# Image block: gated inverted bottleneck, shift convolution and two feed-forward layers

A Trainium2 kernel in raw Bass, and a series of changes to it. Each change is traced through the code, then its result is given.

The kernel takes 32 images of 96 channels by 56 x 56 positions through the layers named above, and each engine runs a static list of steps that `timetable` sorts by time, with several images in flight. Named semaphores order the engines; a step waits for counts computed from its image and, where it has one, its tile of seven rows. In the shift convolution, ACT writes `conv1` results into the padded buffer `G`, Pool zeroes the pads, and ACT applies a Gelu in place. Each tile of `G` is then copied in shifted forms, channels 32 to 63 unshifted, into one of two `SH` buffers, and PE's `combo` matmuls read that buffer. Pool also computes the group-norm roots (`root`) and the sums of `norm_a`.

## The inputs

The reference program's inputs, by name, type and shape:

~~~text
x: float32 [32, 96, 56, 56]
L0_conv_w_exp: float32 [576, 96]
L0_conv_g1: float32 [576]
L0_conv_b1: float32 [576]
L0_conv_m1: float32 [576]
L0_conv_v1: float32 [576]
L0_conv_w_dw: float32 [576, 1, 3, 3]
L0_conv_g2: float32 [576]
L0_conv_b2: float32 [576]
L0_conv_m2: float32 [576]
L0_conv_v2: float32 [576]
L0_conv_w_se1: float32 [24, 576]
L0_conv_b_se1: float32 [24]
L0_conv_w_se2: float32 [576, 24]
L0_conv_b_se2: float32 [576]
L0_conv_w_proj: float32 [96, 576]
L0_conv_g3: float32 [96]
L0_conv_b3: float32 [96]
L0_conv_m3: float32 [96]
L0_conv_v3: float32 [96]
L0_ffn_W1: float32 [384, 96]
L0_ffn_b1: float32 [384]
L0_ffn_W2: float32 [96, 384]
L0_ffn_b2: float32 [96]
L1_conv_w1: float32 [96, 96]
L1_conv_b1: float32 [96]
L1_conv_w21: float32 [96, 96]
L1_conv_b21: float32 [96]
L1_conv_w22: float32 [96, 96]
L1_conv_b22: float32 [96]
L1_conv_w3: float32 [96, 96]
L1_conv_b3: float32 [96]
L1_conv_gn1_w: float32 [96]
L1_conv_gn1_b: float32 [96]
L1_conv_gn2_w: float32 [96]
L1_conv_gn2_b: float32 [96]
L1_ffn_W1: float32 [384, 96]
L1_ffn_b1: float32 [384]
L1_ffn_W2: float32 [96, 384]
L1_ffn_b2: float32 [96]
~~~

## The kernel

This version passes the check below. Parts that the changes do not touch are left out, as marked.

~~~python
import math
import concourse.bass as bass
from concourse import mybir
fp32, fp16, fp8, i32 = mybir.dt.float32, mybir.dt.float16, mybir.dt.float8e5, mybir.dt.int32
ALU = mybir.AluOpType
ACT = mybir.ActivationFunctionType
NIMG, C, HH, WW = 32, 96, 56, 56
NPOS = HH * WW
ROWS = 7
NT = HH // ROWS
TW = ROWS * WW
MID, SEH = 576, 24
NCH = MID // 128
CW = MID - NCH * 128
NCK = NCH + 1
NDV = NCH - 1
AHEAD = 2
PH = 4
UNITS, SLOTS = 4, 4
NGL = (MID - NDV * 128) // 32
NGR = NGL + SLOTS
PW = WW + 2
TAPS = 9
HALF = HH // 2
NTH = HALF // ROWS
QH = HALF // PH
EROWS = QH + 1
XROWS = PH * (2 * QH + 1)
HID, NHC = 4 * C, 4 * C // 128
GP = WW + 1
GLEN = (HH + 2) * GP + 2
SW = ROWS * GP
VR, VW = 32, NPOS // 32
VT = VR // NT
QUAD = 32
SEEDS, NEWT = 3, 7
RSQRT_SEED = float(0x5F3759DF - 2 * (1 << 23) - (1 << 31))
ROOT_K = math.sqrt(0.75)
EPS_BN, EPS_LNC, EPS_LNT, EPS_GN = 1e-3, 1e-6, 1e-5, 1e-5
EPS_B = (EPS_LNT, EPS_LNC, EPS_LNT)
RING = 3
XSLOTS = 4
SPLIT = 4
NQ = C // 32
PERIOD = 10000
TIMES = {
# ... lines 47 to 59 left out
    "PE": {
# ... lines 61 to 75 left out
        "combo": (25049, 25250, 25338, 25449, 25630, 25658, 26191, 26548),
        "fold": (25227, 25423, 25604, 25665, 25763, 26227, 26593, 26600), "gn 1": (26917,), "gn_var 1": (27225,),
        "gn_weights": (27375,), "conv3": (27378, 27414, 27440, 27643, 28877, 29493, 29821, 30003),
        "center 2": (27572, 27700, 28742, 29328, 29560, 29838, 30301, 30621),
# ... lines 80 to 104 left out
    "DVE": {
        "rstd_a": (5379,), "norm_a": (5750, 5783, 6037, 6665, 6805, 7192, 7448, 7467),
        "dw 0 1": (8931, 9250, 9378, 9380, 9911, 10004, 10285, 10345, 10570),
        "dw 1 0": (9967, 10641, 11226, 11396, 13006, 13054, 13350, 13776, 14218),
# ... lines 109 to 111 left out
        "x1": (17957, 18116, 18310, 18328, 18458, 18625, 18753, 19009), "rstd 0": (19545,),
        "norm 0": (20281, 20321, 20407, 20612, 20789, 21026, 21302, 21310),
        "quant 0": (20370, 20629, 20768, 21027, 21270, 21395, 21587, 21905),
        "add 0": (20902, 21269, 21356, 21592, 21598, 21998, 22190, 22224), "rstd 1": (22708,),
        "norm 1": (23009, 23030, 23184, 23291, 23516, 23682, 23880, 24044),
        "stats": (23185, 23560, 23652, 23979, 24003, 24347, 24378, 24415), "gn 0": (24545,), "gn_spread 0": (24611,),
        "gn_var 0": (24631,), "gn_affine 0": (24714,),
        "sum": (26334, 26420, 26461, 26795, 26859, 26884, 26969, 26989), "gn 1": (27026,), "gn_spread 1": (27049,),
        "gn_var 1": (27054,), "gn_affine 1": (27225,), "gn_weights": (27268,),
        "x2": (27296, 27468, 27956, 28269, 29355, 29412, 29912, 29951), "rstd 2": (30724,),
        "norm 2": (31501, 31920, 32631, 32993, 34325, 34510, 34782, 34817),
        "quant 1": (32453, 32978, 33053, 33134, 34573, 35096, 35301, 35471),
        "add 1": (33577, 34219, 34634, 35263, 35576, 36014, 37287, 37362),
    },
    "POOL": {
        "norm_a": (7380, 7563, 10331, 12320, 12554, 12760, 13721, 14241), "gn 0": (24932,), "root 0": (25640,),
        "root 1": (28036,),
    },
}
LEAD = {
    1: ("load_x", "reload_x", "center_a", "var_a", "rstd_a", "fetch_a", "norm_a", "save_s", "expand 0", "expand 1", "dw 0 1"),
    0: ("expand 2", "dw 1 0", "dw 1 1", "dw 2 0", "dw 2 1", "silu2 0", "silu2 1", "silu2 2", "texp 0", "texp 1",
        "texp 2", "texp 3", "tconv 0", "tconv 1", "tconv 2", "tconv 3", "se1", "se2", "se3", "fetch_s", "proj", "x1", "center 0", "var 0",
        "rstd 0"),
    -2: ("fetch 2", "norm 2", "up 1", "quant 1", "down 1", "add 1", "store"),
}
WHOLE = ("rstd_a", "rstd", "se1", "se2", "se3", "gn", "gn_spread", "gn_var", "gn_affine", "gn_weights", "root")
USES_RING = ("center_a", "center", "expand", "texp", "tconv", "se1", "se2", "proj", "down", "fold")
def lead_of(family):
    return next((lead for lead, families in LEAD.items() if family in families), -1)
def timetable():
    plan = {engine: [] for engine in TIMES}
    for engine, families in TIMES.items():
        for family, times in families.items():
            name, *index = family.split()
            for t, time in enumerate(times):
                step = (name, *map(int, index)) if name in WHOLE else (name, *map(int, index), t)
                plan[engine] += [(PERIOD * m + time, m - lead_of(family), step) for m in range(NIMG)]
        plan[engine].sort()
    return plan
def with_banks():
# ... lines 153 to 156 left out
    free = {bank: bank - PERIOD * NIMG for bank in range(RING)}
    sums = {}
    bank_of = {}
    out = {"PE": []}
    for _, i, step in plan["PE"]:
        bank = prev = None
        if step[0] in USES_RING:
            bank = min(free, key=lambda b: free[b])
            prev = last[bank]
            last[bank] = (step, i)
            reader = ("x1", step[1]) if step[0] == "proj" else step
            bank_of[i, reader] = bank
            free[bank] = read_at[i, reader]
        elif step[0] in ("var", "var_a") and step[-1] == 0:
            which = "sums_a" if step[0] == "var_a" or step[1] == 0 else "sums_b"
            prev = sums.get(which)
            sums[which] = (step, i)
        out["PE"].append((i, step, bank, prev))
    for engine in ("SP", "ACT", "DVE", "POOL"):
        out[engine] = [(i, step, bank_of.get((i, step)), None) for _, i, step in plan[engine]]
    return out
def program(nc, x, w, out, s_dram, var_dram):
    sb = nc.alloc_sbuf_tensor
    XFULL = [sb(f"x{n}", [128, NPOS], fp32) for n in range(2)]
    X = [buf[0:C, :] for buf in XFULL]
    XL = [sb(f"x_in{n}", [128, TW], fp32) for n in range(XSLOTS)]
    XCA = sb("xc_a", [128, XROWS * WW], fp32)
    Hm = [sb(f"mid{n}", [128, PW * PW], fp32) for n in range(2)]
    ACC0 = [sb(f"conv0_{n}", [128, HALF * WW], fp32) for n in range(2)]
    ACC = [None] + [sb(f"conv{k}", [128, NPOS], fp32) for k in range(1, NCH)]
    ACC4 = sb("conv4", [128, HALF * WW], fp32)
    EB = sb("phases", [128, SLOTS, EROWS * PW], fp32)
    FB = sb("phases_on", [128, SLOTS, QH * PW], fp32)
    SQA = [sb(f"sq_a{n}", [128, TW], fp32) for n in range(2)]
    RAFULL = [sb(f"r_a{n}", [128, TW], fp32) for n in range(2)]
    RA = [buf[0:C, :] for buf in RAFULL]
    XN8 = [sb(f"xn8_{n}", [128, TW], fp8) for n in range(2)]
    XC0 = sb("xc_0", [C, NPOS], fp32)
    GFULL = sb("g", [128, GLEN], fp32)
    G = GFULL[0:C, :]
    XCB = G[:, 0:NPOS]
    SHFULL = sb("shifted", [128, 2 * 4 * SW], fp32)
    SH = [SHFULL[:, n * 4 * SW:(n + 1) * 4 * SW].rearrange("p (u n) -> p u n", u=4) for n in range(2)]
    XC2 = SHFULL[0:C, 0:NPOS]
    n16, n8 = NHC * TW, NHC * TW // 2
    HB = sb("hidden", [128, n16 + n8], fp32)
# ... lines 203 to 205 left out
    Q8 = [hidden8[:, n, :, :] for n in range(2)]
    T0 = sb("gelus", [128, NQ * TW], fp32)
    T = [buf[:, 0:NQ * TW].rearrange("p (m n) -> p m n", m=NQ) for buf in (T0, HB)]
    Y2 = [sb(f"ffn_out{n}", [C, TW], fp16) for n in range(2)]
    SQB = [sb(f"sq_b{n}", [128, TW], fp32) for n in range(2)]
    RB = [sb(f"r_b{n}", [C, TW], fp32) for n in range(2)]
    WEXP = sb("w_exp", [128, MID], fp32)
    BN = sb("bn", [128, 4, NCK], fp32)
    SCB = sb("bn_affine", [128, 2, NCK], fp32)
    WDW = sb("w_dw", [128, NDV, TAPS], fp32)
    BSE2 = sb("b_se2", [128, NCK], fp32)
    WP = sb("w_proj", [128, NCK + 1, C], fp32)
    WPS = sb("w_proj_gated", [128, NCK + 1, C], fp32)
# ... lines 219 to 224 left out
    TWZ = sb("w_toeplitz", [128, NGR * 3 * 2, 32], fp32)
    CEN = sb("centering", [128, C], fp32)
    MEAN = sb("mean_w", [C, C], fp32)
    ROW = sb("row_select", [128, VR - 1 + QUAD], fp32)
    WL1 = sb("w_l1", [128, 2, C], fp32)
    VL1 = sb("v_l1", [C, 8], fp32)
    WC = sb("w_combo", [128, 2, C], fp32)
    FOLD = sb("fold", [128, 32], fp32)
# ... lines 233 to 237 left out
    SUMS = sb("pool_sums", [128, 2 * NDV - 1 + PH * UNITS], fp32)
    GATE = sb("gate", [128, 3, NCK], fp32)
    V, Y, TMP = ({th: RAFULL[n][C:C + VR, j * VW:(j + 1) * VW] for n, th in enumerate("ab")} for j in range(3))
    HALVED = sb("minus_half", [C, 1], fp32)
    ST = sb("bn_stats", [C, NT, 6], fp32)
    GN = sb("gn_small", [C, 12], fp32)
    AG_M, AG_V, MU, DV, EV, GV, GY, GT, GA, GC, GM, B3C = range(12)
    ring = [nc.alloc_psum_tensor(f"bank{n}", [128, 512], fp32) for n in range(RING)]
    small_a, small_b = (nc.alloc_psum_tensor(f"sums_{th}", [128, 512], fp32) for th in "ab")
    PB = nc.alloc_psum_tensor("b_banks", [128, 3, 512], fp32)
    VPS = {"a": small_a[C:C + VR, 0:VW], "c": small_a[C:C + VR, 128:128 + VW], "b": small_b[C:C + VR, 0:VW]}
    GNP = small_b[0:C, 400:404]
    names = """rows_cleared weights_loaded w1_loadable w1_centred late_loaded constants_ready setup_dve setup_pool
        centered_a squared_a varsummed_a seed_a rstd_a rstd_stored_a normed_a xplus_a
        expanded activated1 convolved0 convolved1 activated2 t_expanded t_activated t_copied t_convolved t_activated2
        se_matmul se_scalar se_vector projected layer0_done
        centered_c squared_c varsummed_c seed_c rstd_c rstd_stored_c
        centered_b squared_b varsummed_b seed_b rstd_b rstd_stored_b normed_b normed_f
        up_done up_evacuated biased quantised down_done down_evacuated down_biased ffn_added
        conv1_done conv1_evacuated stats_done gn_vector gn_matmul gn_rstd gn_affine g_padded gelu1_done
        combos_done gelus_done folded z_stored w3_scaled conv3_done conv3_added""".split()
    sem = {n: nc.alloc_semaphore(n) for n in names}
    rstd_loaded = {th: [nc.alloc_semaphore(f"rstd_loaded_{th}{n}") for n in range(2)] for th in "ab"}
    x_loaded = [nc.alloc_semaphore(f"x_loaded{n}") for n in range(XSLOTS)]
    s_stored = [nc.alloc_semaphore(f"s_stored{n}") for n in range(XSLOTS)]
    s_loaded = [nc.alloc_semaphore(f"s_loaded{n}") for n in range(2)]
    shifted = [nc.alloc_semaphore(f"shifted{n}") for n in range(2)]
    stored = [nc.alloc_semaphore(f"stored{t}") for t in range(NT)]
    N_EXP = NDV * NT - (NTH - 1)
    N_TE, N_TC = UNITS * SLOTS, UNITS * PH
    N_COPY = 2 * SLOTS
    N_DW = [(NDV - 1) * TAPS, NDV * TAPS]
    N_S2 = 2 * NDV - 1
    N_SHIFT = 5
    GN_V, GN_P = 5, 3
    def at(count):
        return max(count, 0)
    def ffn(f, image):
        return NT * (min(2 * image + 2, 2 * NIMG - 1) if f else max(2 * image - 1, 0))
    fetches = [(frame - (L == 2), L, t) for frame in range(NIMG + 1)
               for L, tiles in ((0, range(NT)), (2, range(SPLIT)), (1, range(NT)), (2, range(SPLIT, NT)))
               for t in tiles if 0 <= frame - (L == 2) < NIMG]
    fetch_of = {fetch: n for n, fetch in enumerate(fetches)}
    def tile(buf, t, p=C):
        return buf[0:p, t * TW:(t + 1) * TW]
    def conv(k, h):
        return ACC[k][:, h * HALF * WW:(h + 1) * HALF * WW] if k else ACC0[h][:, :]
    def expanded_tiles(image, k, t):
        return N_EXP * image + NT * k + t + 1 - (NTH - 1)
    def taps(image, k, h):
        return N_DW[h] * image + TAPS * (k if h else k - 1)
    def xc_tile(t, p=C):
        return XCA[0:p, WW + t * TW:WW + (t + 1) * TW]
    def xc_phase(s, h):
        return XCA[:, :].rearrange("p (q s w) -> p s q w", s=PH, w=WW)[:, s, QH * h:QH * h + EROWS, :]
    def slot_of(u, p):
        return (NGL + p, 0) if u == 0 else (p, u - 1) if u < UNITS - 1 else (SLOTS + p % 2, p // 2)
    def channel_of(group):
        return NDV * 128 + 32 * group if group < NGL else 32 * (group - NGL)
    def phase_rows(buf, p, q, c):
        return buf[:, p, :].rearrange("p (q w) -> p q w", w=PW)[:, 0:q, c:c + WW]
    def conv_rows(u, r):
        half = conv(0, 0) if u == 0 else conv(NDV, u - 1) if u < UNITS - 1 else ACC4[:, :]
        return half.rearrange("p (q r w) -> p r q w", r=PH, w=WW)[:, r, :, :]
    def mid_rows(n, r, rows, c=1):
        return Hm[n][:, :].rearrange("p (h w) -> p h w", w=PW)[:, r:r + rows, c:c + WW]
    def g_rows(r, rows):
        a = (r + 1) * GP + 1
        return G[:, a:a + rows * GP].rearrange("p (h w) -> p h w", w=GP)[:, :, 0:WW]
    def g_pads():
        return G[:, 2 * GP:2 * GP + HH * GP].rearrange("p (h w) -> p h w", w=GP)[:, :, 0:1]
    def col(c):
        return GN[:, c:c + 1]
    def rows(ap):
        return ap.rearrange("p (h w) -> p h w", w=WW)
    def wait_sums(pe, prev):
        if prev is None:
            return
        (name, *a), i = prev
        if name == "var_a":
            pe.wait_ge(sem["seed_a"], at(2 * (i + 1) + 1))
        elif a[0] == 0:
            pe.wait_ge(sem["seed_c"], at(2 * i + 1))
        else:
            pe.wait_ge(sem["seed_b"], at(2 * (2 * (i - 1) + a[0] - 1) + 1))
    def wait_bank(pe, prev):
# ... lines 324 to 338 left out
        elif name == "down":
            pe.wait_ge(sem["down_evacuated"], at(ffn(a[0], i - 1 - a[0]) + a[1] + 1))
        elif name == "fold":
            pe.wait_ge(sem["z_stored"], at(NT * (i - 1) + a[0] + 1))
# ... lines 343 to 349 left out
        def after(n):
            nc.vector.wait_ge(sem[s], at(base + n))
# ... lines 352 to 369 left out
    def vector_seed(y, v, s, base):
        nc.vector.wait_ge(sem[s], at(base + 1))
        nc.vector.tensor_scalar(y.bitcast(i32), v.bitcast(i32), -0.5, RSQRT_SEED, ALU.mult, ALU.add)\
            .then_inc(sem[s], 1)
    def sync_steps(sp):
        def rstd_out(th, row, bufs, count):
            sp.wait_ge(sem[f"rstd_{th}"], at(NEWT * count))
            dram = var_dram[row]
            sp.dma_start(dram.rearrange("(r c) -> r c", r=VR), Y[bufs]).then_inc(sem[f"rstd_stored_{th}"], 16)
        def rstd_in(th, row, t, stored_rows, buf):
            if t == 0:
                sp.wait_ge(sem[f"rstd_stored_{th}"], at(16 * stored_rows))
            sp.dma_start(buf[:, :], var_dram[row][t * TW:(t + 1) * TW].partition_broadcast(C))\
                .then_inc(rstd_loaded["a" if th == "a" else "b"][t % 2], 16)
        for i, (name, *arg), _, _ in plan["SP"]:
            a, b, e, n, parity = i, i - 1, i - 2, i + 1, i % 2
            XA, XB = X[parity], X[1 - parity]
# ... lines 387 to 411 left out
            elif name == "rstd":
                L = arg[0]
                if L == 0:
                    sp.wait_ge(sem["normed_f"], at(ffn(0, a - 1) + NT if a else 0))
                    rstd_out("c", "c", "a", a + 1)
                elif L == 1:
                    sp.wait_ge(sem["normed_b"], at(NT * b))
                    rstd_out("b", "b", "b", 2 * b + 1)
                else:
                    sp.wait_ge(sem["normed_f"], at(ffn(1, b - 1) + NT if b else 0))
                    rstd_out("b", "d", "b", 2 * b + 2)
            elif name == "fetch":
# ... lines 424 to 426 left out
                if turn >= 2:
# ... lines 428 to 430 left out
                    else:
                        sp.wait_ge(sem["normed_f"], at(ffn(by // 2, last) + u + 1))
                if L == 0:
                    rstd_in("c", "c", t, m + 1, RB[t % 2])
                else:
                    rstd_in("b", "d" if L == 2 else "b", t, 2 * m + L, RB[t % 2])
            elif name == "texp":
                u, p = arg
                sp.wait_ge(sem["t_activated"], at(N_TE * a + SLOTS * u + p + 1))
                sp.dma_start(FB[0:64, p, :], EB[64:128, p, 0:QH * PW]).then_inc(sem["t_copied"], 16)
                sp.dma_start(FB[64:128, p, :], EB[0:64, p, PW:EROWS * PW]).then_inc(sem["t_copied"], 16)
            elif name == "shift":
                t = arg[0]
                if t == 0:
                    sp.wait_ge(sem["g_padded"], at(3 * (b + 1)))
                sp.wait_ge(sem["gelu1_done"], at(NT // 2 * b + min((ROWS * t + ROWS) // (2 * ROWS) + 1, NT // 2)))
                sp.wait_ge(sem["combos_done"], at(NQ * (NT * b + t - 1)))
                if t == 0 and b:
                    sp.wait_ge(sem["normed_f"], at(ffn(1, b - 1) + NT))
                a0 = (ROWS * t + 1) * GP + 1
                buf = SH[t % 2]
                sp.dma_start(buf[32:64, :, :], G[32:64, a0:a0 + SW].unsqueeze(1).to_broadcast([32, 4, SW]))\
                    .then_inc(shifted[t % 2], 16)
                for g, d in ((0, -1), (2, 1)):
                    sp.dma_start(buf[32 * g:32 * g + 32, 0, :], G[32 * g:32 * g + 32, a0 - d:a0 - d + SW])\
                        .then_inc(shifted[t % 2], 16)
                    src = bass.AP(tensor=GFULL, offset=32 * g * GLEN + a0 - d * GP - d,
                                  ap=[[GLEN, 32], [d, 3], [1, SW]])
                    sp.dma_start(buf[32 * g:32 * g + 32, 1:4, :], src).then_inc(shifted[t % 2], 16)
            elif name == "fetch_s":
                t = arg[0]
                sp.wait_ge(s_stored[t % XSLOTS], at(16 * (NT // XSLOTS * a + t // XSLOTS + 1)))
                if t == 0 and has_next:
                    sp.wait_ge(sem["normed_a"], at(NT * (n + 1)))
                load_s(sp, a, t)
            elif name == "store":
                t = arg[0]
                sp.wait_ge(sem["ffn_added"], at(ffn(1, e) + t + 1))
                sp.dma_start(out[e, :, t * TW:(t + 1) * TW], tile(XA, t)).then_inc(stored[t], 16)
    def load_x(sp, n, t):
        sp.dma_start(XL[t % XSLOTS][0:C, :], x[n, :, t * TW:(t + 1) * TW]).then_inc(x_loaded[t % XSLOTS], 16)
    def store_s(sp, n, t):
        sp.wait_ge(sem["xplus_a"], at(NT * n + t + 1))
        sp.dma_start(s_dram[n, :, t * TW:(t + 1) * TW], XL[t % XSLOTS][0:C, :]).then_inc(s_stored[t % XSLOTS], 16)
    def load_s(sp, a, t):
        sp.wait_ge(sem["layer0_done"], at(NT * a + t - 1 if t >= 2 else 0))
        sp.dma_start(RA[t % 2][:, :], s_dram[a, :, t * TW:(t + 1) * TW]).then_inc(s_loaded[t % 2], 16)
    def tensor_steps(pe):
        mm = nc.tensor.matmul
        def columns(o, weights, x, start=True, stop=True):
            for j in range(0, weights.shape[-1], QUAD):
                last = mm(o[j:j + QUAD, :], weights[:, j:j + QUAD], x, start=start, stop=stop)
            return last
        def var_rows(th, t, sq):
            for j in range(VT):
                r = VT * t + j
                last = mm(VPS[th], ROW[:, VR - 1 - r:VR - 1 - r + QUAD], sq[:, j * VW:(j + 1) * VW],
                          start=(r == 0), stop=(r == VR - 1))
            last.then_inc(sem[f"varsummed_{th}"], 1)
        for i, (name, *arg), bank, prev in plan["PE"]:
            a, b, e, n, parity = i, i - 1, i - 2, i + 1, i % 2
            XA, XB = X[parity], X[1 - parity]
# ... lines 493 to 559 left out
            elif name == "center":
# ... lines 561 to 563 left out
                elif L == 1:
                    pe.wait_ge(sem["ffn_added"], at(ffn(0, b) + t + 1))
                else:
                    pe.wait_ge(sem["conv3_added"], at(NT * b + t + 1))
# ... lines 568 to 580 left out
            elif name == "up":
                f, t = arg
                m = e if f else b
                pe.wait_ge(sem["up_evacuated"], at(ffn(f, m) + t))
                if f == 0 and t == 0:
                    pe.wait_ge(sem["conv3_added"], at(NT * m))
                if f == 1 and t == SPLIT and b < NIMG:
                    pe.wait_ge(sem["conv1_evacuated"], at(NT * (b + 1)))
                pe.wait_ge(sem["normed_f"], at(ffn(f, m) + t + 1))
                for c in range(NHC):
                    last = columns(PB[:, c, 0:TW], W1Q[:, f, 128 * c:128 * c + 128], XN8[t % 2][:, :])
                last.then_inc(sem["up_done"], 1)
            elif name == "down":
                f, t = arg
                m = e if f else b
                wait_bank(pe, prev)
                pe.wait_ge(sem["quantised"], at(ffn(f, m) + t + 1))
                for c in range(NHC):
                    last = columns(ring[bank][0:C, 0:TW], W2Q[:, f, c, :], Q8[t % 2][:, c, :],
                                   start=(c == 0), stop=(c == NHC - 1))
                last.then_inc(sem["down_done"], 1)
            elif name == "conv1":
                t = arg[0]
                pe.wait_ge(sem["normed_b"], at(NT * b + t + 1))
                if t == 0:
                    pe.wait_ge(sem["up_evacuated"], at(ffn(1, b - 1) + SPLIT if b and SPLIT else ffn(0, b) + NT))
                elif t >= 3:
                    pe.wait_ge(sem["conv1_evacuated"], at(NT * b + t - 2))
                columns(PB[0:C, t % 3, 0:TW], WL1[:, 0, :], tile(GFULL, t, 128))\
                    .then_inc(sem["conv1_done"], 1)
            elif name == "gn":
                pe.wait_ge(sem["gn_vector"], at(GN_V * (2 * b + arg[0]) + 1))
                mm(GNP[:, 0:1], MEAN[:, :], GN[:, AG_M:AG_M + 1], start=True, stop=True).then_inc(sem["gn_matmul"], 1)
            elif name == "gn_var":
                pe.wait_ge(sem["gn_vector"], at(GN_V * (2 * b + arg[0]) + 4))
                mm(GNP[:, 1:2], MEAN[:, :], GN[:, EV:EV + 1], start=True, stop=True).then_inc(sem["gn_matmul"], 1)
            elif name == "gn_weights":
                pe.wait_ge(sem["gn_affine"], at(GN_P * (2 * b + 2)))
                mm(GNP[:, 2:3], WL1[0:C, 1, :], GN[:, GC:GC + 1], start=True, stop=True)\
                    .then_inc(sem["gn_matmul"], 1)
            elif name == "combo":
                t = arg[0]
                pe.wait_ge(shifted[t % 2], at(16 * N_SHIFT * (NT // 2 * b + t // 2 + 1)))
                for m in range(NQ):
                    if t:
                        pe.wait_ge(sem["gelus_done"], at(NQ * (NT * b + t - 1) + m + 1))
                    elif m == 0:
                        pe.wait_ge(sem["conv1_evacuated"], at(NT * (b + 1)))
                        if b:
                            pe.wait_ge(sem["up_evacuated"], at(ffn(1, b - 1) + NT))
                    for u in range(4):
                        last = mm(rows(PB[32 * u:32 * u + 32, m, 0:TW]), WC[:, u // 2, 32 * m:32 * m + 32],
                                  SH[t % 2][:, u, :].rearrange("p (h w) -> p h w", w=GP)[:, :, 0:WW],
                                  start=True, stop=True)
                    last.then_inc(sem["combos_done"], 1)
            elif name == "fold":
                t = arg[0]
                pe.wait_ge(sem["gelus_done"], at(NQ * (NT * b + t + 1)))
                wait_bank(pe, prev)
                for m in range(NQ):
                    last = mm(ring[bank][32 * m:32 * m + 32, 0:TW], FOLD[:, :], T[t % 2][:, m, :], start=True, stop=True)
                last.then_inc(sem["folded"], 1)
# ... lines 643 to 651 left out
    def scalar_steps(act):
        f = nc.scalar.activation
        def center_out(src, xc, sq, s):
            f(xc, src, ACT.Copy)
            f(sq, src, ACT.Square).then_inc(sem[s], 1)
        for i, (name, *arg), bank, _ in plan["ACT"]:
            a, b, e, n, parity = i, i - 1, i - 2, i + 1, i % 2
            has_next = n < NIMG
            if name == "center_a":
                t = arg[0]
                if t == 0:
                    act.wait_ge(sem["expanded"], at(N_EXP * n))
                    act.wait_ge(sem["t_expanded"], at(N_TE * n))
                    act.wait_ge(sem["varsummed_c"], at(NT * a))
                    act.wait_ge(sem["xplus_a"], at(NT * n))
                act.wait_ge(sem["varsummed_a"], at(NT * n + t - 1))
                act.wait_ge(sem["centered_a"], at(NT * n + t + 1))
                center_out(ring[bank][0:C, 0:TW], xc_tile(t), SQA[t % 2][0:C, :], "squared_a")
            elif name == "expand":
                k, t = arg
                m = n if k < AHEAD else a
                if k == 0:
                    t += NTH - 1
                if t == 0 and k < AHEAD or t == NTH - 1 and k == 0:
                    act.wait_ge(sem["convolved0"], at(taps(m - 1, k + 1, 0) + TAPS))
                if t == NTH - 1:
# ... lines 678 to 715 left out
            elif name == "center":
                L, t = arg
                o = ring[bank][0:C, 0:TW]
                if L == 0:
                    if t == 0 and has_next:
                        act.wait_ge(sem["varsummed_a"], at(NT * (n + 1)))
                    act.wait_ge(sem["normed_f"], at(ffn(0, a - 1) + t + 1 if a else 0))
                    act.wait_ge(sem["varsummed_c"], at(NT * a + t - 1))
                    act.wait_ge(sem["centered_c"], at(NT * a + t + 1))
# ... lines 725 to 752 left out
            elif name == "conv1":
                t = arg[0]
                if t == 0:
                    act.wait_ge(sem["combos_done"], at(NQ * NT * b))
                act.wait_ge(sem["conv1_done"], at(NT * b + min(t + 2, NT)))
                f(g_rows(ROWS * t, ROWS), rows(PB[0:C, t % 3, 0:TW]), ACT.Identity, bias=VL1[:, 0:1])\
                    .then_inc(sem["conv1_evacuated"], 1)
            elif name == "gelu1":
                u = arg[0]
                if u == 0:
                    act.wait_ge(sem["gn_affine"], at(GN_P * (2 * b + 1)))
                r = g_rows(2 * ROWS * u, 2 * ROWS)
                f(r, r, ACT.Gelu, scale=GN[:, GA:GA + 1], bias=GN[:, GC:GC + 1]).then_inc(sem["gelu1_done"], 1)
            elif name == "combo":
                t = arg[0]
                act.wait_ge(sem["folded"], at(NT * b + t - 1))
                if t == 1 and b:
                    act.wait_ge(sem["quantised"], at(ffn(1, b - 1) + NT))
                for m in range(NQ):
                    act.wait_ge(sem["combos_done"], at(NQ * (NT * b + t) + m + 1))
                    f(T[t % 2][:, m, :], PB[:, m, 0:TW], ACT.Gelu).then_inc(sem["gelus_done"], 1)
            elif name == "fold":
# ... lines 775 to 777 left out
    def vector_steps(dve):
        v = nc.vector
        def seed(th, q, eps, bufs):
            dve.wait_ge(sem[f"varsummed_{th}"], at(NT * (q + 1)))
            dve.wait_ge(sem[f"rstd_{th}"], at(NEWT * q))
            dve.wait_ge(sem[f"rstd_stored_{th}"], at(16 * q))
            s = f"seed_{th}"
            v.tensor_scalar(V[bufs], VPS[th], 1.0 / C, eps, ALU.mult, ALU.add).then_inc(sem[s], 1)
            vector_seed(Y[bufs], V[bufs], s, 2 * q)
            dve.wait_ge(sem[s], at(2 * (q + 1)))
            vector_newton(Y[bufs], V[bufs], TMP[bufs], f"rstd_{th}", NEWT * q)
        for i, (name, *arg), bank, _ in plan["DVE"]:
            a, b, e, n, parity = i, i - 1, i - 2, i + 1, i % 2
            XA, XB = X[parity], X[1 - parity]
# ... lines 792 to 837 left out
            elif name == "rstd":
                L = arg[0]
# ... lines 840 to 845 left out
            elif name == "norm":
# ... lines 847 to 852 left out
                else:
                    dve.wait_ge(sem["up_done"], at(ffn(L // 2, m) + t - 1))
                    v.tensor_tensor(XN8[t % 2][0:C, :], tile(XC2 if L else XC0, t), RB[t % 2][:, :], ALU.mult,
                                    saturate=False).then_inc(sem["normed_f"], 1)
            elif name == "quant":
                g, t = arg
# ... lines 859 to 873 left out
            elif name == "stats":
                t = arg[0]
                dve.wait_ge(sem["conv1_evacuated"], at(NT * b + t + 1))
                v.bn_stats(ST[:, t, :], g_rows(ROWS * t, ROWS)).then_inc(sem["stats_done"], 1)
            elif name == "gn":
                g = arg[0]
                q = 2 * b + g
                if g:
                    dve.wait_ge(sem["gelu1_done"], at(NT // 2 * (b + 1)))
                dve.wait_ge(sem["stats_done"], at(NT * (q + 1)))
                v.bn_aggr(GN[:, AG_M:AG_V + 1], ST[:, :, :]).then_inc(sem["gn_vector"], 1)
            elif name == "gn_spread":
                q = 2 * b + arg[0]
                dve.wait_ge(sem["gn_vector"], at(GN_V * q + 1))
                dve.wait_ge(sem["gn_matmul"], at(5 * b + 2 * arg[0] + 1))
                v.tensor_copy(col(MU), GNP[:, 0:1]).then_inc(sem["gn_vector"], 1)
                dve.wait_ge(sem["gn_vector"], at(GN_V * q + 2))
                v.tensor_tensor(col(DV), col(AG_M), col(MU), ALU.subtract).then_inc(sem["gn_vector"], 1)
                dve.wait_ge(sem["gn_vector"], at(GN_V * q + 3))
                v.scalar_tensor_tensor(out=col(EV), in0=col(DV), scalar=col(DV), in1=col(AG_V),
                                       op0=ALU.mult, op1=ALU.add).then_inc(sem["gn_vector"], 1)
            elif name == "gn_var":
                dve.wait_ge(sem["gn_matmul"], at(5 * b + 2 * arg[0] + 2))
                v.tensor_scalar(col(GV), GNP[:, 1:2], 1.0, EPS_GN, ALU.mult, ALU.add)\
                    .then_inc(sem["gn_vector"], 1)
            elif name == "gn_affine":
                g = arg[0]
                q = 2 * b + g
                gain = VL1[:, 4 + 2 * g:5 + 2 * g]
                offset = VL1[:, 5 + 2 * g:6 + 2 * g]
                dve.wait_ge(sem["gn_rstd"], at(q + 1))
                v.tensor_tensor(col(GA), col(GY), gain, ALU.mult).then_inc(sem["gn_affine"], 1)
                dve.wait_ge(sem["gn_affine"], at(GN_P * q + 1))
                v.tensor_tensor(col(GT), col(GA), col(MU), ALU.mult).then_inc(sem["gn_affine"], 1)
                dve.wait_ge(sem["gn_affine"], at(GN_P * q + 2))
                v.tensor_tensor(col(GC), offset, col(GT), ALU.subtract).then_inc(sem["gn_affine"], 1)
            elif name == "gn_weights":
                dve.wait_ge(sem["gn_affine"], at(GN_P * (2 * b + 2)))
                v.tensor_scalar(W3S[0:C, :], WL1[0:C, 1, :], GN[:, GA:GA + 1], None, ALU.mult)\
                    .then_inc(sem["w3_scaled"], 1)
                dve.wait_ge(sem["gn_matmul"], at(5 * (b + 1)))
                v.tensor_tensor(GN[:, B3C:B3C + 1], GNP[:, 2:3], VL1[:, 3:4], ALU.add)\
                    .then_inc(sem["w3_scaled"], 1)
            elif name == "sum":
                t = arg[0]
                dve.wait_ge(sem["z_stored"], at(NT * b + t + 1))
                v.bn_stats(ST[:, t, :], tile(XCB, t)).then_inc(sem["stats_done"], 1)
            elif name == "x2":
                t = arg[0]
                dve.wait_ge(sem["conv3_done"], at(NT * b + t + 1))
                v.scalar_tensor_tensor(out=tile(XB, t), in0=PB[0:C, t % 3, 0:TW], scalar=GN[:, B3C:B3C + 1],
                                       in1=tile(XB, t), op0=ALU.add, op1=ALU.add)\
                    .then_inc(sem["conv3_added"], 1)
    def gpsimd_steps(pool):
        g = nc.gpsimd
        for i, (name, *arg), _, _ in plan["POOL"]:
            a, b, e, n, parity = i, i - 1, i - 2, i + 1, i % 2
            XA, XB = X[parity], X[1 - parity]
            if name == "gn" and arg[0] == 0:
                pool.wait_ge(sem["conv1_done"], at(NT * (b + 1)))
                g.memset(g_pads(), 0.0).then_inc(sem["g_padded"], 1)
                g.memset(G[:, 0:GP + 1], 0.0).then_inc(sem["g_padded"], 1)
                g.memset(G[:, GLEN - GP - 1:], 0.0).then_inc(sem["g_padded"], 1)
            elif name == "root":
                pool.wait_ge(sem["gn_vector"], at(GN_V * (2 * b + arg[0] + 1)))
                g.tensor_tensor(col(GY), col(GV), HALVED[:, :], ALU.pow).then_inc(sem["gn_rstd"], 1)
            elif name == "norm_a":
                t = arg[0]
                pool.wait_ge(sem["normed_a"], at(NT * n + t + 1))
                pool.wait_ge(x_loaded[t % XSLOTS], at(16 * (NT // XSLOTS * (2 * n + 1) + t // XSLOTS + 1)))
                xl = XL[t % XSLOTS][0:C, :]
                g.tensor_tensor(xl, xl, xc_tile(t), ALU.add).then_inc(sem["xplus_a"], 1)
    w1_raw = X[0][:, 0:2 * HID].rearrange("p (f n) -> p f n", f=2)
    w2_raw = ACC0[0][:, 0:2 * NHC * C].rearrange("p (f c n) -> p f c n", f=2, c=NHC)
    bn3_rows = ACC0[0][:, 600:600 + 2 * C]
    b1_raw = ACC0[0][:, 1000:1000 + 2 * NHC].rearrange("p (f c) -> p f c", f=2)
    b2_raw = X[0][:, 1000:1002]
    ident = ACC[1][:, 0:128]
    WT = ACC[2][:, 1000:1000 + NGR * 3 * 2]
    bn1_rows = ACC[3][0:C + 1, 0:4 * MID]
    gain1, offset1, mean1, var1 = (bn1_rows[:, MID * n:MID * n + MID] for n in range(4))
    root1, tmp1 = (ACC[1][0:C + 1, MID * n + 128:MID * n + MID + 128] for n in range(2))
    loads = [(WEXP[0:C, :], w["w_exp"]), (bn1_rows, w["bn1"].partition_broadcast(C + 1)), (WT[:, :], w["w_phase"]), (BN[:, :, :], w["bn"]), (WDW[:, :, :], w["w_dw"]),
             (BSE2[:, :], w["b_se2"]), (WP[:, 0:NCK, :], w["w_proj"]), (SE1[:, :, :], w["w_se1"]),
# ... lines 958 to 965 left out
    def setup_vector(dve):
        v = nc.vector
        count = [0]
        def then(ins):
            count[0] += 1
            ins.then_inc(sem["setup_dve"], 1)
            dve.wait_ge(sem["setup_dve"], count[0])
        for buf in (*XFULL, *XL, *SQA, *SQB, *XN8, SHFULL, WEXP, CEN, WL1, WC, W3S, W1Q):
            then(v.memset(buf[(slice(C, 128),) + (slice(None),) * (len(buf.shape) - 1)], 0.0))
        v.memset(rv, 1.0).then_inc(sem["rows_cleared"], 1)
        dve.wait_ge(sem["rows_cleared"], 1)
# ... lines 977 to 1027 left out
        dve.wait_ge(sem["constants_ready"], 1)
    def setup_gpsimd(pool):
        g = nc.gpsimd
        g.memset(CEN[0:C, :], -1.0 / C).then_inc(sem["setup_pool"], 1)
        g.memset(ident, 0.0).then_inc(sem["setup_pool"], 1)
        pool.wait_ge(sem["setup_pool"], 2)
        g.affine_select(out=CEN[0:C, :], in_=CEN[0:C, :], compare_op=ALU.not_equal, fill=1.0 - 1.0 / C,
                        base=0, pattern=[[-1, C]], channel_multiplier=1).then_inc(sem["setup_pool"], 1)
# ... lines 1036 to 1042 left out
        g.memset(HALVED[:, :], -0.5).then_inc(sem["setup_pool"], 1)
        pool.wait_ge(sem["setup_pool"], n_pool_setup)
        g.memset(ROW[0:C, VR - 1:VR], 1.0).then_inc(sem["late_loaded"], 1)
        pool.wait_ge(sem["late_loaded"], 1)
    plan = with_banks()
    with nc.Block() as block:
        @block.sync
        def _(sp):
            sp.wait_ge(sem["rows_cleared"], 1)
            for dst, src in loads:
                sp.dma_start(dst, src).then_inc(sem["weights_loaded"], 16)
            sync_steps(sp)
            for t in range(NT):
                sp.wait_ge(stored[t], 16 * NIMG)
        @block.gpsimd
        def _(pool):
            setup_gpsimd(pool)
            pool.wait_ge(sem["constants_ready"], 1)
            gpsimd_steps(pool)
        @block.vector
        def _(dve):
            setup_vector(dve)
            dve.wait_ge(sem["late_loaded"], 1)
            vector_steps(dve)
        @block.scalar
        def _(act):
            act.wait_ge(sem["constants_ready"], 1)
            act.wait_ge(sem["late_loaded"], 1)
            scalar_steps(act)
        @block.tensor
        def _(pe):
            pe.wait_ge(sem["w1_loadable"], 1)
            nc.tensor.matmul(ring[0][0:C, 0:C], CEN[:, :], WL1[:, 0, :], start=True, stop=True)\
                .then_inc(sem["w1_centred"], 1)
            pe.wait_ge(sem["constants_ready"], 1)
            pe.wait_ge(sem["late_loaded"], 1)
            tensor_steps(pe)
def kernel(**inputs):
# ... lines 1081 to 1084 left out
    def chunks(v):
        full = v[:NCH * 128].reshape(NCH, 128, *v.shape[1:])
        last = np.concatenate([v[NCH * 128:]] * 2)[None]
        return np.ascontiguousarray(np.moveaxis(np.concatenate([full, last]), 0, 1))
    def phases(v):
        t = np.zeros((PH, 32, NGR, 3, 2), np.float32)
        taps = v.reshape(NGR, 32, 3, 3).transpose(1, 0, 2, 3)
        for r in range(2):
            for dy in range(3):
                t[r + dy, :, :, :, r] = taps[:, :, dy, :]
        return t.reshape(128, NGR * 3 * 2)
# ... lines 1096 to 1121 left out
    ap = {n: nc.dram_tensor(f"in_{n}", v.shape, fp32, kind="ExternalInput").ap() for n, v in arrays.items()}
    out = nc.dram_tensor("out", (NIMG, C, NPOS), fp32, kind="ExternalOutput").ap()
    s_dram = nc.dram_tensor("x_plus_norm", (NIMG, C, NPOS), fp32).ap()
    var_dram = {th: nc.dram_tensor(f"rstd_row_{th}", (NPOS,), fp32).ap() for th in "abcd"}
# ... lines 1126 to 1129 left out
~~~

## The check

Each version is built for the chip and then run in the instruction-level simulator with its race detector on. The run must end, and the outputs must be finite and agree with the reference within bounds. A version can fail by a data race (a PSUM bank conflict among them), a semaphore race, a deadlock, NaN or inf, wrong values, a read of memory that it has not written, or a refusal by the build. The simulator fills memory that was never written with NaN and refuses most reads of bytes that still belong to an earlier tile.

## Change 1, to the kernel above

This one passes the check and is taken as given; later changes start from it.

~~~diff
--- before.py
+++ after.py
@@ -124,7 +124,8 @@
         "add 1": (33577, 34219, 34634, 35263, 35576, 36014, 37287, 37362),
     },
     "POOL": {
-        "norm_a": (7380, 7563, 10331, 12320, 12554, 12760, 13721, 14241), "gn 0": (24932,), "root 0": (25640,),
+        "shift": (24940, 24945, 25198, 25620, 25855, 25918, 26366, 26519),
+        "norm_a": (7380, 7563, 10331, 12320, 12554, 12760, 13721, 14241), "gn 0": (24932,), "root 0": (24935,),
         "root 1": (28036,),
     },
 }
@@ -254,7 +255,7 @@
         centered_c squared_c varsummed_c seed_c rstd_c rstd_stored_c
         centered_b squared_b varsummed_b seed_b rstd_b rstd_stored_b normed_b normed_f
         up_done up_evacuated biased quantised down_done down_evacuated down_biased ffn_added
-        conv1_done conv1_evacuated stats_done gn_vector gn_matmul gn_rstd gn_affine g_padded gelu1_done
+        conv1_done conv1_evacuated stats_done gn_vector gn_matmul gn_rstd gn_affine g_padded gelu1_done unshifted
         combos_done gelus_done folded z_stored w3_scaled conv3_done conv3_added""".split()
     sem = {n: nc.alloc_semaphore(n) for n in names}
     rstd_loaded = {th: [nc.alloc_semaphore(f"rstd_loaded_{th}{n}") for n in range(2)] for th in "ab"}
@@ -268,7 +269,7 @@
     N_COPY = 2 * SLOTS
     N_DW = [(NDV - 1) * TAPS, NDV * TAPS]
     N_S2 = 2 * NDV - 1
-    N_SHIFT = 5
+    N_SHIFT = 4
     GN_V, GN_P = 5, 3
     def at(count):
         return max(count, 0)
@@ -449,8 +450,6 @@
                     sp.wait_ge(sem["normed_f"], at(ffn(1, b - 1) + NT))
                 a0 = (ROWS * t + 1) * GP + 1
                 buf = SH[t % 2]
-                sp.dma_start(buf[32:64, :, :], G[32:64, a0:a0 + SW].unsqueeze(1).to_broadcast([32, 4, SW]))\
-                    .then_inc(shifted[t % 2], 16)
                 for g, d in ((0, -1), (2, 1)):
                     sp.dma_start(buf[32 * g:32 * g + 32, 0, :], G[32 * g:32 * g + 32, a0 - d:a0 - d + SW])\
                         .then_inc(shifted[t % 2], 16)
@@ -621,6 +620,7 @@
             elif name == "combo":
                 t = arg[0]
                 pe.wait_ge(shifted[t % 2], at(16 * N_SHIFT * (NT // 2 * b + t // 2 + 1)))
+                pe.wait_ge(sem["unshifted"], at(NT * b + t + 1))
                 for m in range(NQ):
                     if t:
                         pe.wait_ge(sem["gelus_done"], at(NQ * (NT * b + t - 1) + m + 1))
@@ -926,19 +926,38 @@
                     .then_inc(sem["conv3_added"], 1)
     def gpsimd_steps(pool):
         g = nc.gpsimd
+        sums = copies = 0
         for i, (name, *arg), _, _ in plan["POOL"]:
             a, b, e, n, parity = i, i - 1, i - 2, i + 1, i % 2
             XA, XB = X[parity], X[1 - parity]
             if name == "gn" and arg[0] == 0:
+                pool.wait_ge(sem["unshifted"], copies)
+                pool.wait_ge(sem["xplus_a"], sums)
                 pool.wait_ge(sem["conv1_done"], at(NT * (b + 1)))
                 g.memset(g_pads(), 0.0).then_inc(sem["g_padded"], 1)
                 g.memset(G[:, 0:GP + 1], 0.0).then_inc(sem["g_padded"], 1)
                 g.memset(G[:, GLEN - GP - 1:], 0.0).then_inc(sem["g_padded"], 1)
+            elif name == "shift":
+                t = arg[0]
+                if t == 0:
+                    pool.wait_ge(sem["g_padded"], at(3 * (b + 1)))
+                pool.wait_ge(sem["gn_rstd"], 2 * b + 1)
+                pool.wait_ge(sem["gelu1_done"], at(NT // 2 * b + min((ROWS * t + ROWS) // (2 * ROWS) + 1, NT // 2)))
+                pool.wait_ge(sem["combos_done"], at(NQ * (NT * b + t - 1)))
+                if t == 0 and b:
+                    pool.wait_ge(sem["normed_f"], at(ffn(1, b - 1) + NT))
+                a0 = (ROWS * t + 1) * GP + 1
+                pool.wait_ge(sem["xplus_a"], sums)
+                copies += 1
+                g.tensor_copy(SH[t % 2][32:64, :, :], G[32:64, a0:a0 + SW].unsqueeze(1).to_broadcast([32, 4, SW]))\
+                    .then_inc(sem["unshifted"], 1)
             elif name == "root":
                 pool.wait_ge(sem["gn_vector"], at(GN_V * (2 * b + arg[0] + 1)))
                 g.tensor_tensor(col(GY), col(GV), HALVED[:, :], ALU.pow).then_inc(sem["gn_rstd"], 1)
             elif name == "norm_a":
                 t = arg[0]
+                pool.wait_ge(sem["unshifted"], copies)
+                sums += 1
                 pool.wait_ge(sem["normed_a"], at(NT * n + t + 1))
                 pool.wait_ge(x_loaded[t % XSLOTS], at(16 * (NT // XSLOTS * (2 * n + 1) + t // XSLOTS + 1)))
                 xl = XL[t % XSLOTS][0:C, :]
~~~

## Change 2, on top of change 1

~~~diff
--- before.py
+++ after.py
@@ -931,8 +931,6 @@
             a, b, e, n, parity = i, i - 1, i - 2, i + 1, i % 2
             XA, XB = X[parity], X[1 - parity]
             if name == "gn" and arg[0] == 0:
-                pool.wait_ge(sem["unshifted"], copies)
-                pool.wait_ge(sem["xplus_a"], sums)
                 pool.wait_ge(sem["conv1_done"], at(NT * (b + 1)))
                 g.memset(g_pads(), 0.0).then_inc(sem["g_padded"], 1)
                 g.memset(G[:, 0:GP + 1], 0.0).then_inc(sem["g_padded"], 1)
@@ -953,6 +951,7 @@
                     .then_inc(sem["unshifted"], 1)
             elif name == "root":
                 pool.wait_ge(sem["gn_vector"], at(GN_V * (2 * b + arg[0] + 1)))
+                pool.wait_ge(sem["unshifted"], copies)
                 g.tensor_tensor(col(GY), col(GV), HALVED[:, :], ALU.pow).then_inc(sem["gn_rstd"], 1)
             elif name == "norm_a":
                 t = arg[0]
~~~

The change drops the `unshifted` and `xplus_a` waits before Pool's `G` memsets and adds an `unshifted` wait before the `root` instruction. Two things are to be checked: whether the remaining `conv1_done` wait orders those memsets after every earlier `tensor_copy` read of `G`, and whether `copies` at each `root` counts only copies that can complete before it.

`conv1_done` at `NT * (b + 1)` needs PE's `conv1` tile 7 of image b, which waits `conv1_evacuated` at 8b + 5. ACT raises that count only after its tile 0 passes `act.wait_ge(sem["combos_done"], at(NQ * NT * b))`, and every combo counted there first waited `unshifted` for its own tile. All 8b earlier copies have therefore read `G` before the memsets write it. The dropped `xplus_a` wait covered `norm_a`, which touches `XL` and `xc_tile`, no byte of `G`. Both it and the memsets span partitions 0 to 95, so each Q7 core stays on its own sixteen. Each copy keeps its own `xplus_a` wait.

`copies` is a counter advanced as Pool's stream is built: it holds 8b at `root 0` (24935), before that image's shifts, and 8b + 8 at `root 1` (28036), after them (24940 to 26519). Those copies need `gelu1_done`, which rests on `root 0`, and `combos_done` no higher than 3(8b + 6). Neither needs `root 1`. Each counted copy is issued ahead of the wait, so `unshifted` reaches the count.

Verdict: it passes the check.

Result: the version passed the check.

## Change 3, on top of change 1

~~~diff
--- before.py
+++ after.py
@@ -941,7 +941,6 @@
                 t = arg[0]
                 if t == 0:
                     pool.wait_ge(sem["g_padded"], at(3 * (b + 1)))
-                pool.wait_ge(sem["gn_rstd"], 2 * b + 1)
                 pool.wait_ge(sem["gelu1_done"], at(NT // 2 * b + min((ROWS * t + ROWS) // (2 * ROWS) + 1, NT // 2)))
                 pool.wait_ge(sem["combos_done"], at(NQ * (NT * b + t - 1)))
                 if t == 0 and b:
@@ -953,6 +952,7 @@
                     .then_inc(sem["unshifted"], 1)
             elif name == "root":
                 pool.wait_ge(sem["gn_vector"], at(GN_V * (2 * b + arg[0] + 1)))
+                pool.wait_ge(sem["unshifted"], copies)
                 g.tensor_tensor(col(GY), col(GV), HALVED[:, :], ALU.pow).then_inc(sem["gn_rstd"], 1)
             elif name == "norm_a":
                 t = arg[0]
~~~

The change removes the `gn_rstd` wait from Pool's `shift` step and adds a wait on `unshifted` before the `root` instruction. Two things are to be checked: whether the `gelu1_done` wait already implies that `root 0` of the same image has completed before the `tensor_copy`, and whether `unshifted` can reach `copies` at each `root` without depending on that `root`.

Tile 0 of `shift` waits `gelu1_done` at 4b + 1, which is ACT's `gelu1` with `u == 0` for image b. That step waits `gn_affine` at `GN_P * (2 * b + 1)`, or 6b + 3. DVE makes increments 6b + 1 to 6b + 3 in `gn_affine 0`, which begins with `dve.wait_ge(sem["gn_rstd"], at(q + 1))`, that is 2b + 1. Pool raises `gn_rstd` once per `root`, on the `tensor_tensor` itself, and `root 0` of image b is number 2b + 1. The chain from `gelu1_done` therefore already includes the completed `root 0`, and tiles 1 to 7 wait equal or higher counts.

At `root 0` (24935) `copies` is 8b, all from earlier images. At `root 1` (28036) it is 8b + 8, with image b's shifts issued at 24940 to 26519. The last copy needs `combos_done` at 3(8b + 6) and `gelu1_done` at 4b + 4; both rest on `root 0` and on earlier copies, not on `root 1`. Every counted copy stands ahead of the waiting `root` in Pool's stream, so the count is reached.

Verdict: it passes the check.

Result: the version passed the check.

## Change 4, on top of change 1

~~~diff
--- before.py
+++ after.py
@@ -450,6 +450,8 @@
                     sp.wait_ge(sem["normed_f"], at(ffn(1, b - 1) + NT))
                 a0 = (ROWS * t + 1) * GP + 1
                 buf = SH[t % 2]
+                sp.dma_start(buf[32:64, :, :], G[32:64, a0:a0 + SW].unsqueeze(1).to_broadcast([32, 4, SW]))\
+                    .then_inc(shifted[t % 2], 16)
                 for g, d in ((0, -1), (2, 1)):
                     sp.dma_start(buf[32 * g:32 * g + 32, 0, :], G[32 * g:32 * g + 32, a0 - d:a0 - d + SW])\
                         .then_inc(shifted[t % 2], 16)
@@ -953,6 +955,7 @@
                     .then_inc(sem["unshifted"], 1)
             elif name == "root":
                 pool.wait_ge(sem["gn_vector"], at(GN_V * (2 * b + arg[0] + 1)))
+                pool.wait_ge(sem["unshifted"], copies)
                 g.tensor_tensor(col(GY), col(GV), HALVED[:, :], ALU.pow).then_inc(sem["gn_rstd"], 1)
             elif name == "norm_a":
                 t = arg[0]
~~~

The change adds back the SP DMA into `buf[32:64, :, :]` beside Pool's `tensor_copy`, leaves `N_SHIFT` at 4, and adds an `unshifted` wait before `root`. Two things are to be checked: whether the DMA and `tensor_copy` writes to `SH[t % 2][32:64]` are ordered against each other, and whether PE's `shifted` threshold covers every DMA that increments it.

For tile 0 of image 0, SP's restored DMA writes `buf[32:64, :, :]`, four runs of 399 floats on 32 partitions of `SH[0]`. Before it SP waits `g_padded` at 3, `gelu1_done` at 1 and `combos_done` at 0. Pool's `tensor_copy` writes the same `SH[t % 2][32:64, :, :]` after those waits, `gn_rstd` at 1 and `xplus_a` at 16, two images of eight sums. Pool never waits on `shifted`, and SP's `shift` step never waits on `unshifted`. Two writes to the same bytes are thus unordered: a data race on `SH`. Both copy the same `G` bytes, so this overlap alone would leave right values on a chip; the detector's rule is what it breaks.

SP now posts five DMAs, 80 counts, per tile, while PE waits `16 * N_SHIFT`, 64 for tile 0. Combo 0 can therefore start with a DMA still landing, a second and real fault. It comes later, because combo 0 also waits `unshifted` at 1, raised by the very `tensor_copy` that already conflicts.

Verdict: it fails with a data race.

Result: the version failed with a data race.

~~~text
RaceCondition: Single-core race (core 0)
WRITE(shifted) without proper synchronization with prior op WRITE(shifted) that updates shifted0 to 16, but this WRITE only waited on shifted0 >= 0. The prior op is SDMA packets on HWDGE queue of SP (qSPDynamicHW) engines 0,1,2,3,4,5,6,7,8,9,10,11,12,13,14,15 (#186 on engine 0).
Prior Instruction I-394 :  SP DMACopy wait:S[combos_done]>=0 out=[dt.float32@shifted_set+102144:[[3192, 32], [399, 4], [1, 399]]] in=[dt.float32@g_set+105914:[[3308, 32], [0, 4], [1, 399]]] queue=qSPDynamicHW mode=Copy oob_is_err=True cce_op=AluOpType.bypass single_packet=False ant_dge_precooked=False  update:S[shifted0]+=16
[cut]
~~~
